# A change to a kernel

A Trainium2 kernel in Tile for eight cores. Each change is traced through the code before it is run; then its result is given, and at the end why.

## The inputs

From the reference program:

~~~python
kernel_name = 'mk_xattn_ffn_d1_seqx_r4_3fc444'
~~~

The reference program's inputs, by name, type and shape, before any split over the cores:

~~~text
x: bfloat16 [128, 128, 256]
ctx_1024: bfloat16 [128, 128, 256]
L0_xattn_Wq: bfloat16 [256, 256]
L0_xattn_Wk: bfloat16 [256, 256]
L0_xattn_Wv: bfloat16 [256, 256]
L0_xattn_lambda_q1: bfloat16 [8]
L0_xattn_lambda_q2: bfloat16 [8]
L0_xattn_lambda_k1: bfloat16 [8]
L0_xattn_lambda_k2: bfloat16 [8]
L0_ffn_gate_w: bfloat16 [16, 256]
L0_ffn_w_gate: bfloat16 [16, 256, 128]
L0_ffn_w_up: bfloat16 [16, 256, 128]
L0_ffn_w_down: bfloat16 [16, 128, 256]
L0_ffn_ws_gate: bfloat16 [256, 128]
L0_ffn_ws_up: bfloat16 [256, 128]
L0_ffn_ws_down: bfloat16 [128, 256]
~~~

## The kernel

This version passes the check below. Parts that the changes do not touch are left out, as marked.

~~~python
from collections import deque
import concourse.bass as bass
import concourse.tile as tile
from concourse import mybir
from concourse.replica_groups import CoreAddress, get_dma_mask_from_physical, logical_to_physical_core_id
BF = mybir.dt.bfloat16
F16 = mybir.dt.float16
F32 = mybir.dt.float32
U32 = mybir.dt.uint32
I32 = mybir.dt.int32
ACT = mybir.ActivationFunctionType
ALU = mybir.AluOpType
AX = mybir.AxisListType
P = 128
NB = 16
D = 256
NE = 16
GROUPS = [[2 * g, 2 * g + 1] for g in range(8)]
R_LO = 1e-30
CHUNKS = [list(range(0, 6)), list(range(6, 12)), list(range(12, 16))]
def input_shard_spec():
    s = ("core_a", "core_b", "hbm")
    return {"x": (s, None, None), "ctx_1024": (s, None, None)}
def to_rank0(arm):
    phys = logical_to_physical_core_id(arm.logical - arm.logical % 8, arm.pa.node_id)
    a = CoreAddress.from_physical(phys)
    return a.pnc, a.rid, get_dma_mask_from_physical(arm.pa.phys, phys)
def kernel(tc, ins, outs):
    nc = tc.nc
    out = outs[0]
    x_in, ctx_in = ins["x"], ins["ctx_1024"]
    from contextlib import ExitStack
    with ExitStack() as es:
        ET = mybir.EngineType
        es.enter_context(tc.manual_schedule(engines={ET.PE, ET.Activation, ET.DVE, ET.Pool, ET.SP}))
        cp = es.enter_context(tc.tile_pool(name="const", bufs=1))
        pp = es.enter_context(tc.tile_pool(name="persist", bufs=1))
        wk = es.enter_context(tc.tile_pool(name="work", bufs=2))
        es_att = ExitStack()
        dp = es.enter_context(tc.tile_pool(name="dram", bufs=1, space=bass.MemoryType.DRAM))
        ps_sc = es.enter_context(tc.tile_pool(name="ps_sc", bufs=3, space=bass.MemoryType.PSUM))
        ps_av = es.enter_context(tc.tile_pool(name="ps_av", bufs=2, space=bass.MemoryType.PSUM))
        ps_ms = es.enter_context(tc.tile_pool(name="ps_ms", bufs=3, space=bass.MemoryType.PSUM))
        ap_ = es_att.enter_context(tc.tile_pool(name="attn", bufs=1))
        wa = es_att.enter_context(tc.tile_pool(name="wattn", bufs=2))
        def ms(name, dt=F32, parts=P):
            return ps_ms.tile([parts, 512 if dt == F32 else 1024], dt, tag="ms", name=name)
        x_sb = pp.tile([P, NB, D], BF, name="x_sb")
        ctx_sb = ap_.tile([P, NB, D], BF, name="ctx_sb")
        wnat = {nm: ap_.tile([P, 2, D], BF, name="nat" + nm) for nm in ("Wq", "Wk", "Wv")}
        def ldx(gi, qx_, qc_):
            lo, hi = GROUPS[gi][0], GROUPS[gi][-1] + 1
            qx_.dma_start(x_sb[:, lo:hi, :], x_in[lo:hi].rearrange("b t d -> t b d"))
            qc_.dma_start(ctx_sb[:, lo:hi, :], ctx_in[lo:hi].rearrange("b t d -> t b d"))
        def ldw(nm, q):
            q.dma_start(wnat[nm][:], ins["L0_xattn_" + nm][:, :].rearrange("(c p) i -> p c i", p=P))
# ... lines 57 to 60 left out
        lv = ap_.tile([P, 4, 8], BF, name="lv")
# ... lines 62 to 65 left out
        gnat = ap_.tile([NE, D], BF, name="gnat")
        nc.sync.dma_start(gnat[:], ins["L0_ffn_gate_w"][:, :])
        wgu = [cp.tile([P, NE + 1, 2, P], BF, name=f"wgu{z}") for z in range(2)]
        wd = cp.tile([P, NE + 1, D], BF, name="wd")
        ones = cp.tile([P, P], BF, name="ones")
        nc.vector.memset(ones[:], 1.0)
        onesh = cp.tile([P, P], F16, name="onesh")
        nc.vector.memset(onesh[:], 1.0)
        ident = cp.tile([P, P], BF, name="ident")
        nc.gpsimd.affine_select(ident[:], ones[:], pattern=[[1, P]], compare_op=ALU.is_equal, fill=0.0, base=0, channel_multiplier=-1)
        identh = cp.tile([P, P], F16, name="identh")
        nc.gpsimd.affine_select(identh[:], onesh[:], pattern=[[1, P]], compare_op=ALU.is_equal, fill=0.0, base=0, channel_multiplier=-1)
        mh = cp.tile([P, 4], F32, name="mh")
        nc.vector.memset(mh[:], -0.5)
        Va = ap_.tile([P, 8, NE, 17], BF, name="Va")
        nc.vector.memset(Va[:, :, :, 16:17], 1.0)
        Qx = [pp.tile([P, 8, 2, 256], BF, name=f"Qx{i}") for i in range(2)]
        nc.vector.memset(Qx[0][:], 0.0)
        nc.gpsimd.memset(Qx[1][:], 0.0)
        su = cp.tile([P, P], BF, name="su")
        lti = cp.tile([NE, NE], BF, name="lti")
        io = cp.tile([P, NE], F32, name="io")
        iot = cp.tile([NE, 40], F32, name="iot")
        zt = cp.tile([P, D], F16, name="zt")
        jm = cp.tile([P, 8], F32, name="jm")
        WT = {}
        def wtrans(nm):
            wt = cp.tile([P, 2, D], BF, name="T" + nm)
            pt = ms("ptw", BF)
            for kk in range(2):
                for c in range(2):
                    nc.tensor.transpose(pt[:, kk * D + c * P:kk * D + (c + 1) * P], wnat[nm][:, c, kk * P:(kk + 1) * P], ident[:])
            if nm == "Wv":
                nc.vector.tensor_copy(wt[:].rearrange("p k d -> p (k d)"), pt[:, 0:512])
            else:
                nc.scalar.copy(
                    wt[:].rearrange("p k (g i j) -> p (k g) i j", i=8, j=8),
                    pt[:, 0:512].rearrange("p (g j i) -> p g i j", i=8, j=8))
            WT[nm] = wt
        def late_setup():
            nc.vector.memset(zt[:], 0.0)
            nc.gpsimd.affine_select(su[:], ones[:], pattern=[[1, P]], compare_op=ALU.is_gt, fill=0.0, base=0, channel_multiplier=-1)
            yield
            nc.gpsimd.affine_select(lti[:], ones[0:NE, 0:NE], pattern=[[1, NE]], compare_op=ALU.is_ge, fill=0.0, base=0, channel_multiplier=-1)
            nc.gpsimd.iota(io[:], pattern=[[1, NE]], base=0, channel_multiplier=0, allow_small_or_imprecise_dtypes=True)
            nc.gpsimd.iota(iot[:], pattern=[[P, 40]], base=0, channel_multiplier=0, allow_small_or_imprecise_dtypes=True)
            nc.vector.reduce_sum(jm[:], ident[:].rearrange("p (a j) -> p j a", j=8), axis=AX.X)
            yield
        def late_loads():
            for gi in range(3, len(GROUPS)):
                ldx(gi, nc.sync, nc.sync)
                yield from rest(3)
            for h in range(2):
                for z, nm in ((0, "w_gate"), (1, "w_up")):
                    yield from rest(3)
                    nc.sync.dma_start(wgu[z][:, 8 * h:8 * h + 8, :, :].rearrange("p e c m -> p e (c m)"), ins["L0_ffn_" + nm][8 * h:8 * h + 8].rearrange("e (p c) m -> p e (c m)", c=2))
                yield from rest(3)
                nc.sync.dma_start(wd[:, 8 * h:8 * h + 8, :], ins["L0_ffn_w_down"][8 * h:8 * h + 8].rearrange("e m h -> m e h"))
            yield from rest(2)
            nc.sync.dma_start(wgu[0][:, NE, :, :].rearrange("p c m -> p (c m)"), ins["L0_ffn_ws_gate"][:, :].rearrange("(p c) m -> p (c m)", c=2))
            nc.sync.dma_start(wgu[1][:, NE, :, :].rearrange("p c m -> p (c m)"), ins["L0_ffn_ws_up"][:, :].rearrange("(p c) m -> p (c m)", c=2))
            nc.sync.dma_start(wd[:, NE, :], ins["L0_ffn_ws_down"][:, :])
            for c2 in range(2):
                for q in range(3):
                    yield from rest(3)
                    nc.sync.dma_start(xsd[c2][9 * P * q:9 * P * (q + 1), :].rearrange("(p s) d -> p s d", p=P), zt[:].unsqueeze(1).to_broadcast([P, 9, D]))
        x1 = pp.tile([P, NB, D], F32, name="x1")
        xn2 = pp.tile([P, NB, D], F16, name="xn2")
        xn2T = pp.tile([P, 2, NB * P], F16, name="xn2T")
        ob = xn2[:].bitcast(BF)
        st1 = pp.tile([P, NB, 6], F32, name="st1")
        mv1 = pp.tile([P, NB, 2], F32, name="mv1")
        ve1 = pp.tile([P, NB], F32, name="ve1")
        nm1 = pp.tile([P, NB], F32, name="nm1")
        nm2 = pp.tile([P, NB], F32, name="nm2")
        rs1 = pp.tile([P, NB], F32, name="rs1")
        st2 = pp.tile([P, NB, 6], F32, name="st2")
        mv2 = pp.tile([P, NB, 2], F32, name="mv2")
        ve2 = pp.tile([P, NB], F32, name="ve2")
        rs2 = pp.tile([P, NB], F32, name="rs2")
        Rall = pp.tile([P, NB, 32], F32, name="Rall")
        lamn = cp.tile([P, 1], F32, name="lamn")
        gwT = cp.tile([P, 2, NE], BF, name="gwT")
        def small_setup():
            lp = ap_.tile([P, 2, 8], F32, name="lp")
            nc.vector.tensor_mul(lp[:, 0, :], lv[:, 0, :], lv[:, 1, :])
            nc.vector.tensor_mul(lp[:, 1, :], lv[:, 2, :], lv[:, 3, :])
            ls = ap_.tile([P, 2], F32, name="ls")
            nc.vector.reduce_sum(ls[:], lp[:], axis=AX.X)
            le = ap_.tile([P, 2], F32, name="le")
            nc.scalar.activation(le[:], ls[:], ACT.Exp)
            nc.vector.tensor_sub(lamn[:], le[:, 1:2], le[:, 0:1])
            nc.vector.tensor_scalar(lamn[:], lamn[:], -0.8, None, ALU.add)
            yield
            pt = ms("ptg", BF)
            for kk in range(2):
                nc.tensor.transpose(pt[:, kk * NE:(kk + 1) * NE], gnat[:].rearrange("p (d two) -> p two d", two=2)[:, kk, :], ident[0:NE, 0:NE])
            nc.vector.tensor_copy(gwT[:], pt[:, 0:2 * NE].rearrange("p (k e) -> p k e", k=2))
            yield
        G = {}
        live = [0]
        done = [-1]
        tail = [False]
        def acq(n=1):
            while live[0] + n > 3:
                yield
            live[0] += n
        def rel(n=1):
            live[0] -= n
        def rest(n):
            for _ in range(n):
                yield
        def prep(gi):
            grp = GROUPS[gi]
            n = len(grp)
            b0 = grp[0]
            gs = slice(b0, b0 + n)
            for b in grp:
                nc.vector.bn_stats(st1[:, b, :], x_sb[:, b, :])
# ... lines 185 to 189 left out
            xT = wa.tile([P, 2, n * P], F16, tag="xT", name="xT")
            cT = wa.tile([P, 2, n * P], BF, tag="cT", name="cT")
# ... lines 192 to 203 left out
            for b in grp:
                xn = wa.tile([P, D], F16, bufs=4, name="xn")
# ... lines 206 to 208 left out
            for h in range(0, n, 2):
                yield from acq()
                pt = ms("ptx", F16)
                for i in range(2):
                    for kk in range(2):
                        nc.tensor.transpose(pt[:, (kk * 2 + i) * P:(kk * 2 + i + 1) * P], xns[h + i][:, kk * P:(kk + 1) * P], identh[:])
                yield
                nc.vector.tensor_copy(xT[:, :, h * P:(h + 2) * P], pt[:, 0:512].rearrange("p (k t) -> p k t", k=2))
                rel()
                yield
            while done[0] < gi - 2:
                yield
            qx = Qx[gi % 2]
            QT = wa.tile([P, 2, n * P], BF, tag="QT", name="QT")
            KT = wa.tile([P, 2, n * P], BF, tag="KT", name="KT")
            for w, src, dst in ((WT["Wq"], xT, QT), (WT["Wk"], cT, KT)):
                for c in range(2):
                    yield from acq()
# ... lines 227 to 232 left out
                    yield
                if dst is QT:
                    for j in range(8):
                        nc.sync.dma_start(qx[bass.ds(j, 16, step=8), j, :, :], QT[bass.ds(j, 16, step=8), :, :])
            for h in range(0, n, 2):
                yield from acq()
                pv = ms("pv")
# ... lines 240 to 243 left out
                for i in range(2):
                    nc.scalar.copy(Va[:, (b0 + h + i) % 8, :, 0:16], pv[:, i * D:(i + 1) * D].rearrange("p (h d) -> p h d", d=16))
                rel()
                yield
# ... lines 248 to 250 left out
        def scores(b, c, rr):
            qx, KT, bi = G[b]
            if c == 0 and rr == 0:
                cur[b] = (wa.tile([P, 32, P], BF, name="E"), wa.tile([P, 32, 16], F32, name="A"))
            E = cur[b][0]
            scs = []
            for r in range(2):
                sc = ps_sc.tile([P, 512], F32, tag="sc", name="sc")
# ... lines 259 to 269 left out
        def avs(b, c, rr):
            E, A = cur[b]
            va = Va[:, b % 8]
            if rr == 0:
                avt[b, c] = ps_av.tile([P, 16, 17], F32, tag="av", name="av")
            av = avt[b, c]
            for s in [*range(4 * rr, 4 * rr + 4), *range(8 + 4 * rr, 12 + 4 * rr)]:
                nc.tensor.matmul(av[:, s, :], E[:, c * 16 + s, :], va[:, c * 8 + s // 2, :], start=True, stop=True)
        def norm(b, c):
            A = cur[b][1]
            av = avt.pop((b, c))
            cs = slice(c * 16, c * 16 + 16)
            nc.vector.reciprocal(Rall[:, b, cs], av[:, :, 16])
            nc.vector.tensor_tensor(A[:, cs, :], av[:, :, 0:16], Rall[:, b, cs].unsqueeze(2).to_broadcast([P, 16, 16]), ALU.mult)
        posted = [-1]
        def post(b):
            A = cur.pop(b)[1]
            Av = A[:].rearrange("p (h two) d -> p h two d", two=2)
            yield
            t1 = wa.tile([P, 16, 16], F32, name="t1")
            nc.vector.scalar_tensor_tensor(t1[:], Av[:, :, 1, :], lamn[:, 0:1], Av[:, :, 0, :], ALU.mult, ALU.add)
            yield
            (nc.vector if tail[0] else nc.gpsimd).tensor_tensor(x1[:, b, :], t1[:].rearrange("p h d -> p (h d)"), x_sb[:, b, :], ALU.add)
            yield
            yield
            nc.vector.bn_stats(st2[:, b, :], x1[:, b, :])
            nc.vector.bn_aggr(mv2[:, b, :], st2[:, b, :])
            nc.vector.tensor_scalar(ve2[:, b:b + 1], mv2[:, b, 1:2], 1e-5, None, ALU.add)
            yield
            nc.gpsimd.tensor_tensor(rs2[:, b:b + 1], ve2[:, b:b + 1], mh[:, 0:1], ALU.pow)
            yield
            yield
            nc.vector.scalar_tensor_tensor(nm2[:, b:b + 1], mv2[:, b, 0:1], -1.0, rs2[:, b:b + 1], ALU.mult, ALU.mult)
            nc.gpsimd.tensor_scalar(xn2[:, b, :], x1[:, b, :], rs2[:, b:b + 1], nm2[:, b:b + 1], ALU.mult, ALU.add)
            yield
            yield
            yield from acq()
            pt = ms("pt2", F16)
            for kk in range(2):
                nc.tensor.transpose(pt[:, kk * P:(kk + 1) * P], xn2[:, b, :].rearrange("p (d two) -> p two d", two=2)[:, kk, :], identh[:])
            yield
            nc.vector.tensor_copy(xn2T[:, :, b * P:(b + 1) * P], pt[:, 0:256].rearrange("p (k t) -> p k t", k=2))
            rel()
            posted[0] = b
            yield
        def slow_batch(i):
            one = lambda t: t[:, bass.ds(i, 1), :].rearrange("p a d -> p (a d)")
            sw = lambda shape, dt, name: wa.tile(shape, dt, bufs=1, name="slow_" + name)
# ... lines 318 to 333 left out
            for kk in range(2):
                nc.tensor.matmul(pv[:, 0:D], cTs[:, kk, :], WT["Wv"][:, kk, :], start=(kk == 0), stop=(kk == 1))
            va = sw([P, NE, 17], BF, "va")
            nc.vector.memset(va[:], 1.0)
            nc.vector.tensor_copy(va[:, :, 0:16], pv[:, 0:D].rearrange("p (h d) -> p h d", d=16))
            qm = sw([P, 8, 2, P], BF, "qm")
            for j in range(8):
                nc.vector.tensor_scalar(qm[:, j], QTs[:], jm[:, j:j + 1], None, ALU.mult)
            A = wk.tile([P, 32, 16], F32, tag="sil", name="slow_A")
            for c in range(2):
                for r in range(4):
                    lo, s0, j0 = 64 * (r // 2), c * 16 + r * 4, 4 * (r % 2)
                    sc = ms("slow_sc")
                    for j in range(4):
                        nc.tensor.matmul(sc[:, j * P:(j + 1) * P], qm[lo:lo + 64, j0 + j, c, :], KTs[lo:lo + 64, c, :], start=True, stop=True)
                    scv = sc[:].rearrange("p (j k) -> p j k", j=4)
                    mx = sw([P, 4], F32, "mx")
                    nc.vector.reduce_max(mx[:], scv, axis=AX.X)
                    df = wk.tile([P, 4, P], F32, tag="sila", bufs=1, name="slow_df")
                    nc.vector.tensor_tensor(df[:], scv, mx[:].unsqueeze(2).to_broadcast([P, 4, P]), ALU.subtract)
                    e = sw([P, 4, P], BF, "e")
                    nc.scalar.activation(e[:], df[:], ACT.Exp, scale=0.35355339059327373)
                    pt = ms("slow_et", BF)
                    for j in range(4):
                        nc.tensor.transpose(pt[:, j * P:(j + 1) * P], e[:, j, :], ident[:])
                    eT = sw([P, 4, P], BF, "eT")
                    nc.vector.tensor_copy(eT[:].rearrange("p j t -> p (j t)"), pt[:, 0:512])
                    av = ms("slow_av")
# ... lines 362 to 386 left out
        def guard(ci):
# ... lines 388 to 391 left out
            R = Rall[:, b0:b0 + nb, :].rearrange("p b s -> p (b s)")
            gd = pp.tile([P, 4], F32, name=f"gd{ci}")
            okb = pp.tile([P, 1], BF, name=f"okb{ci}")
# ... lines 395 to 404 left out
            fl = pp.tile([1, 1], I32, name=f"fl{ci}")
# ... lines 406 to 417 left out
        fin_b = set()
        def gate(ci):
            bs = CHUNKS[ci]
            nb = len(bs)
            L = pp.tile([P, nb, NE], F32, name=f"L{ci}")
            M8 = pp.tile([P, nb, 8], F32, name=f"M8{ci}")
            I8 = pp.tile([P, nb, 8], U32, name=f"I8{ci}")
# ... lines 425 to 441 left out
            If = pp.tile([P, nb, 2], F32, name=f"If{ci}")
            nc.vector.tensor_copy(If[:], I8[:, :, 0:2])
            m1 = pp.tile([P, nb, NE], BF, name=f"m1{ci}")
            m2 = pp.tile([P, nb, NE], BF, name=f"m2{ci}")
# ... lines 446 to 449 left out
            sg = pp.tile([P, nb, 2], F32, name=f"sg{ci}")
# ... lines 451 to 453 left out
        def weights(ci):
            sg, M8 = G["w", ci], G["M8", ci]
            nb = len(CHUNKS[ci])
            nc.vector.tensor_scalar(sg[:], M8[:, :, 0:2], -1.0, 80.0, ALU.mult, ALU.min)
            yield
            nc.scalar.activation(sg[:], sg[:], ACT.Exp)
            yield
            nc.vector.tensor_scalar(sg[:], sg[:], 1.0, None, ALU.add)
            nc.vector.reciprocal(sg[:], sg[:])
            sm = pp.tile([P, nb], F32, name=f"sm{ci}")
            nc.vector.tensor_tensor(sm[:], sg[:, :, 0], sg[:, :, 1], ALU.add)
            yield
            nc.vector.tensor_scalar(sm[:], sm[:], 1e-20, None, ALU.add)
            nc.vector.reciprocal(sm[:], sm[:])
            nc.vector.scalar_tensor_tensor(sg[:], sm[:].unsqueeze(2).to_broadcast([P, nb, 2]), 2.5, sg[:], ALU.mult, ALU.mult)
            yield
        def act_h(pg, pu, n, h):
            if tail[0]:
                s = wk.tile([P, 512], BF, tag="sil", name="sil")
                nc.scalar.activation(s[:, 0:n], pg, ACT.Silu)
                yield
                nc.vector.tensor_tensor(h, s[:, 0:n], pu, ALU.mult)
            else:
                s = wk.tile([P, 512], F32, tag="sil", name="th")
                nc.scalar.activation(s[:, 0:n], pg, ACT.Tanh, scale=0.5)
                yield
                a = wk.tile([P, 512], F32, tag="sila", bufs=1, name="sila")
                nc.vector.scalar_tensor_tensor(a[:, 0:n], s[:, 0:n], 1.0, pg, ALU.add, ALU.mult)
                nc.vector.scalar_tensor_tensor(h, a[:, 0:n], 0.5, pu, ALU.mult, ALU.mult)
        def shared(ci, hsh):
            bs = CHUNKS[ci]
            for i in range(0, len(bs), 4):
                n = min(4, len(bs) - i) * P
                t0 = bs[i] * P
                yield from acq(2)
                pg, pu = ms("pg"), ms("pu")
                for pz, z in ((pg, 0), (pu, 1)):
                    for kk in range(2):
                        nc.tensor.matmul(pz[:, 0:n], wgu[z][:, NE, kk, :], xn2T[:, kk, t0:t0 + n], start=(kk == 0), stop=(kk == 1))
                yield
                yield from act_h(pg[:, 0:n], pu[:, 0:n], n, hsh[:, i * P:i * P + n])
                rel(2)
                yield
        TM = 2 * 6 + 15
        xsd, yd = [], []
        for ci in range(2):
            xsd.append(dp.tile([TM * P, D], F16, name=f"xsd{ci}"))
            yd.append(dp.tile([TM * P, D], BF, name=f"yd{ci}"))
        def par(gens, width):
            act = []
            gens = deque(gens)
            while gens or act:
                if gens and len(act) < width:
                    act.append(gens.popleft())
                for g in list(act):
                    if next(g, "end") == "end":
                        act.remove(g)
                yield
        def tiles(ci, t0, n, xs, et, yv):
            yield from acq()
            pt = ms("pxs", F16)
            for i in range(n):
                for kk in range(2):
                    nc.tensor.transpose(pt[:, kk * 512 + i * P:kk * 512 + (i + 1) * P], xs[:, t0 + i, :].rearrange("p (d two) -> p two d", two=2)[:, kk, :], identh[:])
            yield
            xsT = wk.tile([P, 2, 512], F16, name="xsT")
            nc.vector.tensor_copy(xsT[:, :, 0:n * P], pt[:].rearrange("p (k t) -> p k t", k=2)[:, :, 0:n * P])
            rel()
            yield
            yield from acq(2)
            ev = []
            for i in range(n):
                ev.append(nc.values_load(et[0:1, t0 + i:t0 + i + 1], engines=[ET.PE], min_val=0, max_val=NE - 1, skip_runtime_bounds_check_because="clamped to 15 by the min above and a count of true comparisons is never negative"))
            pg, pu = ms("pg"), ms("pu")
            for pz, z in ((pg, 0), (pu, 1)):
                for i in range(n):
                    for kk in range(2):
                        nc.tensor.matmul(pz[:, i * P:(i + 1) * P], wgu[z][:, bass.ds(ev[i], 1), kk, :].rearrange("p a m -> p (a m)"), xsT[:, kk, i * P:(i + 1) * P], start=(kk == 0), stop=(kk == 1))
                yield
            h = wk.tile([P, 512], BF, name="h")
            yield from act_h(pg[:, 0:n * P], pu[:, 0:n * P], n * P, h[:, 0:n * P])
            rel(2)
            yield
            Y = wk.tile([P, 4, D], BF, name="Y")
            for i in range(0, n, 2):
                m = min(2, n - i)
                yield from acq()
                py = ms("py")
                for q in range(m):
                    nc.tensor.matmul(py[:, q * D:(q + 1) * D], h[:, (i + q) * P:(i + q + 1) * P], wd[:, bass.ds(ev[i + q], 1), :].rearrange("p a h -> p (a h)"), start=True, stop=True)
                yield
                nc.scalar.copy(Y[:, i:i + m, :], py[:, 0:m * D].rearrange("p (s d) -> p s d", d=D))
                rel()
            nc.sync.dma_start(yv[:, t0:t0 + n, :], Y[:, 0:n, :])
            yield
        def comb(ci, i, b, slu, hsh):
            sg = G["w", ci]
            Yg = wk.tile([P, 2, D], BF, bufs=4, name="Yg")
            dg = wk.tile([P, 2, P], BF, bufs=4, name="dg")
            for k in range(2):
                nc.gpsimd.indirect_dma_start(Yg[:, k, :], None, yd[ci][:], bass.IndirectOffsetOnAxis(slu[:, k, i:i + 1], 0))
                nc.gpsimd.tensor_scalar(dg[:, k, :], ident[:], sg[:, i, k:k + 1], None, ALU.mult)
                yield
            yield from rest(3 if tail[0] else 6)
            yield from acq()
            po = ms("po")
            nc.tensor.matmul(po[:, 0:D], hsh[:, i * P:(i + 1) * P], wd[:, NE, :], start=True, stop=False)
            for k in range(2):
                nc.tensor.matmul(po[:, 0:D], dg[:, k, :], Yg[:, k, :], start=False, stop=(k == 1))
            yield
            nc.vector.tensor_tensor(ob[:, b, :], po[:, 0:D], x1[:, b, :], ALU.add)
            fin_b.add(b)
            rel()
            yield
        def sparse(ci):
            bs = CHUNKS[ci]
            nb = len(bs)
            T = 2 * nb + 15
            yield from gate(ci)
            m1, m2 = G["m", ci]
            M = pp.tile([P, nb, NE], BF, name=f"M{ci}")
            nc.vector.tensor_tensor(M[:], m1[:], m2[:], ALU.add)
            yield
            yield from acq()
# ... lines 578 to 581 left out
            md = pp.tile([NE, P], I32, name=f"md{ci}")
# ... lines 583 to 585 left out
            nt = pp.tile([NE, P], BF, name=f"nt{ci}")
# ... lines 587 to 589 left out
            pr = ms("pr")
            nc.tensor.matmul(pr[:, 0:nb * NE], su[:], M[:].rearrange("p b e -> p (b e)"), start=True, stop=False)
            for i in range(nb - 1):
                nc.tensor.matmul(pr[:, (i + 1) * NE:nb * NE].rearrange("p (b e) -> p b e", e=NE), ones[:], M[:, i:i + 1, :].to_broadcast([P, nb - 1 - i, NE]), start=False, stop=False)
            nc.tensor.matmul(pr[:, 0:nb * NE].rearrange("p (b e) -> p b e", e=NE), nt[:], su[0:NE, 0:NE].unsqueeze(1).to_broadcast([NE, nb, NE]), start=False, stop=True)
            pcum = ms("pcum", parts=NE)
            nc.tensor.matmul(pcum[:, 0:T], lti[:], nt[:, 0:T], start=True, stop=True)
            yield
            prv = pr[:, 0:nb * NE].rearrange("p (b e) -> p b e", e=NE)
            sl = pp.tile([P, 2, nb], F32, name=f"sl{ci}")
            tmps = []
            for k, m in enumerate((m1, m2)):
                tmp = wk.tile([P, 6, NE], F32, name="tmp")
                nc.vector.tensor_tensor(tmp[:, 0:nb, :], m[:], prv, ALU.mult)
                tmps.append(tmp)
            cm = pp.tile([NE, T], BF, name=f"cm{ci}")
            nc.vector.tensor_tensor(cm[:], pcum[:, 0:T], iot[:, 0:T], ALU.is_le)
# ... lines 607 to 609 left out
            slu = pp.tile([P, 2, nb], U32, name=f"slu{ci}")
# ... lines 611 to 616 left out
            et = pp.tile([1, T], I32, name=f"et{ci}")
            nc.vector.tensor_scalar(et[:], pe[0:1, 0:T], 15.0, None, ALU.min)
            rel()
            hsh = pp.tile([P, nb * P], BF, name=f"hsh{ci}")
            def scat():
                sct = []
                for i, b in enumerate(bs):
                    for k in range(2):
                        ins_ = nc.gpsimd.indirect_dma_start(xsd[ci][:], bass.IndirectOffsetOnAxis(slu[:, k, i:i + 1], 0), xn2[:, b, :], None)
                        for o in sct:
                            tc.declare_no_dep(getattr(ins_, "ins", ins_), getattr(o, "ins", o), reason="every scatter of a chunk writes slots of its own")
                        sct.append(ins_)
                        yield
                        if not tail[0]:
                            yield
                yield from rest(3 if tail[0] else 6)
            def rest_of():
                yield from weights(ci)
                yield from shared(ci, hsh)
            yield from par([scat(), rest_of()], 2)
            xs = wk.tile([P, TM, D], F16, bufs=1, tag="xs", name="xs")
            xv = xsd[ci][0:T * P, :].rearrange("(s p) d -> p s d", p=P)
            for lo in range(0, T, 9):
                hi = min(T, lo + 9)
                nc.sync.dma_start(xs[:, lo:hi, :], xv[:, lo:hi, :])
            yield from rest(3 if tail[0] else 6)
            yv = yd[ci][0:T * P, :].rearrange("(s p) d -> p s d", p=P)
            yield from par([tiles(ci, t0, min(4, T - t0), xs, et, yv) for t0 in range(0, T, 4)], 2)
            yield from rest(3 if tail[0] else 6)
            yield from par([comb(ci, i, b, slu, hsh) for i, b in enumerate(bs)], 4)
        def dense(ci):
            bs = CHUNKS[ci]
            nb = len(bs)
            yield from gate(ci)
            yield from weights(ci)
            tail[0] = True
            m1, m2 = G["m", ci]
            sg = G["w", ci]
            route = pp.tile([P, nb, NE], BF, name="route")
            r2 = pp.tile([P, nb, NE], BF, name="r2")
            for m, k, d in ((m1, 0, route), (m2, 1, r2)):
                nc.vector.tensor_tensor(d[:], m[:], sg[:, :, k:k + 1].to_broadcast([P, nb, NE]), ALU.mult)
            nc.vector.tensor_tensor(route[:], route[:], r2[:], ALU.add)
            yield from acq()
            prt = ms("prt", BF, parts=NE)
            for i in range(nb):
                nc.tensor.transpose(prt[:, i * P:(i + 1) * P], route[:, i, :], ident[:])
            rT = pp.tile([NE, nb * P], BF, name="rT")
            nc.vector.tensor_copy(rT[:], prt[:, 0:nb * P])
            rel()
            rD = dp.tile([NE, nb * P], BF, name="rD")
            nc.sync.dma_start(rD[:], rT[:])
            rBs = [Qx[(len(GROUPS) + hf) % 2][:].rearrange("p j c t -> p (j c t)").rearrange("p (e t) -> p e t", e=NE) for hf in range(2)]
            for hf in range(2):
                for q in range(2):
                    nc.sync.dma_start(rBs[hf][:, 8 * q:8 * q + 8, :], rD[8 * q:8 * q + 8, hf * 256:(hf + 1) * 256].unsqueeze(0).to_broadcast([P, 8, 256]))
            yield
            plan = [(hf, es_) for hf in range(nb // 2) for es_ in [[NE]] + [[2 * q, 2 * q + 1] for q in range(8)]]
            pos = {}
            def fin_down(hf, es_, h2):
                if es_[0] == NE:
                    pos[hf] = ps_av.tile([P, 2, D], F32, tag="av", name="po")
                po = pos[hf]
                for t in range(2):
                    for q, e in enumerate(es_):
                        nc.tensor.matmul(po[:, t, :], h2[:, q * 256 + t * P:q * 256 + (t + 1) * P], wd[:, e, :], start=(es_[0] == NE and t == 0), stop=(e == NE - 1 and t == 1))
                if es_[-1] == NE - 1:
                    for t in range(2):
                        b = bs[2 * hf + t]
                        nc.vector.tensor_tensor(ob[:, b, :], po[:, t, :], x1[:, b, :], ALU.add)
                        fin_b.add(b)
            pend = deque()
            for hf, es_ in plan:
                t0 = bs[2 * hf] * P
                gu = [ps_sc.tile([P, 512], F32, tag="sc", name="gu") for _ in range(2)]
                n = len(es_) * 256
                for z in range(2):
                    for q, e in enumerate(es_):
                        for kk in range(2):
                            nc.tensor.matmul(gu[z][:, q * 256:(q + 1) * 256], wgu[z][:, e, kk, :], xn2T[:, kk, t0:t0 + 256], start=(kk == 0), stop=(kk == 1))
                if pend:
                    fin_down(*pend.popleft())
                h2 = wk.tile([P, 512], BF, bufs=3, name="h2")
                s = wk.tile([P, 512], BF, tag="sil", name="sil")
                nc.scalar.activation(s[:, 0:n], gu[0][:, 0:n], ACT.Silu)
                if es_[0] < NE:
                    hh = wk.tile([P, 512], BF, name="hh")
                    nc.vector.tensor_tensor(hh[:], s[:], gu[1][:], ALU.mult)
                    nc.vector.tensor_tensor(h2[:].rearrange("p (e t) -> p e t", e=2), hh[:].rearrange("p (e t) -> p e t", e=2), rBs[hf][:, es_[0]:es_[0] + 2, :], ALU.mult)
                else:
                    nc.vector.tensor_tensor(h2[:, 0:n], s[:, 0:n], gu[1][:, 0:n], ALU.mult)
                pend.append((hf, es_, h2))
                yield
            while pend:
                fin_down(*pend.popleft())
        def run(g):
            for _ in g:
                pass
        posts, bg = [], []
        pgens = [prep(gi) for gi in range(1, len(GROUPS))]
        def rnd():
            for g in list(posts):
                if next(g, "end") == "end":
                    posts.remove(g)
            for g in pgens[:2]:
                if next(g, "end") == "end":
                    pgens.remove(g)
            for g in list(bg):
                if next(g, "end") == "end":
                    bg.remove(g)
        cur_g = [0]
        rn = [0]
        def dummy(n, src=None):
            for i in range(n):
                nc.tensor.matmul(warm[:, 0:P], ones[:], ones[:], start=True, stop=True)
        warm = ms("warm")
        live[0] += 1
        dummy(28)
        p0 = prep(0)
        for _ in range(3):
            next(p0)
        for nm in ("Wq", "Wk", "Wv"):
            wtrans(nm)
        for _ in p0:
            dummy(5)
        for _ in range(9):
            next(pgens[0])
            dummy(5)
        live[0] -= 1
        prev = prev2 = None
        bg += [late_setup(), small_setup(), late_loads()]
        for gi, grp in enumerate(GROUPS):
            cur_g[0] = gi
            while grp[-1] not in G:
                rnd()
            for b in grp:
                for c in range(2):
# ... lines 754 to 763 left out
                    prev, prev2 = (b, c), prev
                for ci, ch in enumerate(CHUNKS[:2]):
                    if b == ch[-1]:
                        bg.append(sparse(ci))
            done[0] = gi
        norm(*prev2)
        for rr in range(2):
            avs(prev[0], prev[1], rr)
        norm(*prev)
        posts.append(post(prev[0]))
        bg.insert(0, dense(2))
        while 2 not in guarded:
            rnd()
        es_att.close()
        fin = es.enter_context(tc.tile_pool(name="fin", bufs=1))
        pid0 = nc.sync.partition_id()
        ov = out[:, :, :].rearrange("(r b) t d -> t r b d", r=8)
        pieces = [(0, 6), (6, 6), (12, 2), (14, 2)]
        evs = [fin.tile([P, 8, nb, D], BF, name=f"ev{b0}") for b0, nb in pieces]
        def send(k, cc):
            b0, nb = pieces[k]
            ev = evs[k]
            for arm in tc.SwitchCoreId([ET.Pool]):
                pid, rid, mask = to_rank0(arm)
                r = arm.logical % 8
                cc.remote_dma(ev[:, r].rearrange("p b d -> p (b d)"), ob[:, b0:b0 + nb, :].rearrange("p b d -> p (b d)"), remote_sem=cc.sems[k], pid=pid, routing_id=rid, dma_engine_mask=mask)
                if r == 0:
                    cc.wait_inc(cc.sems[k], 4 * 16 + 4 * 8, acquire=[ev[:]])
            with tc.If(pid0 < 1):
                for i in range(nb):
                    nc.sync.dma_start(ov[:, :, b0 + i, :], ev[:, :, i, :])
        with tc.collective(replica_groups=[list(range(8))], shared_outs=[ev[:] for ev in evs], sems=len(pieces)) as cc:
            k = 0
            while posts or bg or k < len(pieces):
                rnd()
                while k < len(pieces) and all(b in fin_b for b in range(pieces[k][0], sum(pieces[k]))):
                    send(k, cc)
                    k += 1
~~~

## The check

Each version is built for the chip and then run in the instruction-level simulator with its race detector on. The run must end, and the outputs must be finite and agree with the reference within bounds. A version can fail by a data race, a semaphore race, a deadlock, NaN or inf, wrong values, a read of memory that it has not written, or a refusal by the build. The simulator fills memory that was never written with NaN and refuses most reads of bytes that still belong to an earlier tile. Tile gives a tile its slot at its first write; tiles of one tag take their slots in the order in which the code first writes them, while other ready work may be reordered; a deadlock over slots is found when the kernel is built.

## Change 1, to the kernel above

~~~diff
--- before.py
+++ after.py
@@ -17,7 +17,7 @@
 NE = 16
 GROUPS = [[2 * g, 2 * g + 1] for g in range(8)]
 R_LO = 1e-30
-CHUNKS = [list(range(0, 6)), list(range(6, 12)), list(range(12, 16))]
+CHUNKS = [list(range(0, 8)), list(range(8, 13)), list(range(13, 16))]
 def input_shard_spec():
     s = ("core_a", "core_b", "hbm")
     return {"x": (s, None, None), "ctx_1024": (s, None, None)}
@@ -79,9 +79,10 @@
         nc.vector.memset(mh[:], -0.5)
         Va = ap_.tile([P, 8, NE, 17], BF, name="Va")
         nc.vector.memset(Va[:, :, :, 16:17], 1.0)
-        Qx = [pp.tile([P, 8, 2, 256], BF, name=f"Qx{i}") for i in range(2)]
+        Qx = [pp.tile([P, 8, 2, 256], BF, name=f"Qx{i}") for i in range(3)]
         nc.vector.memset(Qx[0][:], 0.0)
         nc.gpsimd.memset(Qx[1][:], 0.0)
+        nc.vector.memset(Qx[2][:], 0.0)
         su = cp.tile([P, P], BF, name="su")
         lti = cp.tile([NE, NE], BF, name="lti")
         io = cp.tile([P, NE], F32, name="io")
@@ -126,9 +127,10 @@
             nc.sync.dma_start(wgu[1][:, NE, :, :].rearrange("p c m -> p (c m)"), ins["L0_ffn_ws_up"][:, :].rearrange("(p c) m -> p (c m)", c=2))
             nc.sync.dma_start(wd[:, NE, :], ins["L0_ffn_ws_down"][:, :])
             for c2 in range(2):
-                for q in range(3):
+                for q in range(0, TMs[c2], 8):
                     yield from rest(3)
-                    nc.sync.dma_start(xsd[c2][9 * P * q:9 * P * (q + 1), :].rearrange("(p s) d -> p s d", p=P), zt[:].unsqueeze(1).to_broadcast([P, 9, D]))
+                    n = min(8, TMs[c2] - q)
+                    nc.sync.dma_start(xsd[c2][P * q:P * (q + n), :].rearrange("(p s) d -> p s d", p=P), zt[:].unsqueeze(1).to_broadcast([P, n, D]))
         x1 = pp.tile([P, NB, D], F32, name="x1")
         xn2 = pp.tile([P, NB, D], F16, name="xn2")
         xn2T = pp.tile([P, 2, NB * P], F16, name="xn2T")
@@ -172,6 +174,11 @@
             live[0] += n
         def rel(n=1):
             live[0] -= n
+        slots = {"t": 2, "c": 4}
+        def take(k):
+            while slots[k] == 0:
+                yield
+            slots[k] -= 1
         def rest(n):
             for _ in range(n):
                 yield
@@ -216,11 +223,11 @@
                 nc.vector.tensor_copy(xT[:, :, h * P:(h + 2) * P], pt[:, 0:512].rearrange("p (k t) -> p k t", k=2))
                 rel()
                 yield
-            while done[0] < gi - 2:
-                yield
-            qx = Qx[gi % 2]
+            while done[0] < gi - 3:
+                yield
+            qx = Qx[gi % 3]
             QT = wa.tile([P, 2, n * P], BF, tag="QT", name="QT")
-            KT = wa.tile([P, 2, n * P], BF, tag="KT", name="KT")
+            KT = wa.tile([P, 2, n * P], BF, bufs=3, tag="KT", name="KT")
             for w, src, dst in ((WT["Wq"], xT, QT), (WT["Wk"], cT, KT)):
                 for c in range(2):
                     yield from acq()
@@ -233,7 +240,7 @@
                     yield
                 if dst is QT:
                     for j in range(8):
-                        nc.sync.dma_start(qx[bass.ds(j, 16, step=8), j, :, :], QT[bass.ds(j, 16, step=8), :, :])
+                        (nc.scalar if gi == 0 and j % 2 else nc.sync).dma_start(qx[bass.ds(j, 16, step=8), j, :, :], QT[bass.ds(j, 16, step=8), :, :])
             for h in range(0, n, 2):
                 yield from acq()
                 pv = ms("pv")
@@ -336,16 +343,16 @@
             va = sw([P, NE, 17], BF, "va")
             nc.vector.memset(va[:], 1.0)
             nc.vector.tensor_copy(va[:, :, 0:16], pv[:, 0:D].rearrange("p (h d) -> p h d", d=16))
-            qm = sw([P, 8, 2, P], BF, "qm")
-            for j in range(8):
-                nc.vector.tensor_scalar(qm[:, j], QTs[:], jm[:, j:j + 1], None, ALU.mult)
             A = wk.tile([P, 32, 16], F32, tag="sil", name="slow_A")
             for c in range(2):
                 for r in range(4):
                     lo, s0, j0 = 64 * (r // 2), c * 16 + r * 4, 4 * (r % 2)
                     sc = ms("slow_sc")
+                    qm = sw([P, 4, P], BF, "qm")
                     for j in range(4):
-                        nc.tensor.matmul(sc[:, j * P:(j + 1) * P], qm[lo:lo + 64, j0 + j, c, :], KTs[lo:lo + 64, c, :], start=True, stop=True)
+                        nc.vector.tensor_scalar(qm[:, j], QTs[:, c, :], jm[:, j0 + j:j0 + j + 1], None, ALU.mult)
+                    for j in range(4):
+                        nc.tensor.matmul(sc[:, j * P:(j + 1) * P], qm[lo:lo + 64, j, :], KTs[lo:lo + 64, c, :], start=True, stop=True)
                     scv = sc[:].rearrange("p (j k) -> p j k", j=4)
                     mx = sw([P, 4], F32, "mx")
                     nc.vector.reduce_max(mx[:], scv, axis=AX.X)
@@ -494,11 +501,11 @@
                 yield from act_h(pg[:, 0:n], pu[:, 0:n], n, hsh[:, i * P:i * P + n])
                 rel(2)
                 yield
-        TM = 2 * 6 + 15
+        TMs = [2 * len(c) + 15 for c in CHUNKS[:2]]
         xsd, yd = [], []
         for ci in range(2):
-            xsd.append(dp.tile([TM * P, D], F16, name=f"xsd{ci}"))
-            yd.append(dp.tile([TM * P, D], BF, name=f"yd{ci}"))
+            xsd.append(dp.tile([TMs[ci] * P, D], F16, name=f"xsd{ci}"))
+            yd.append(dp.tile([TMs[ci] * P, D], BF, name=f"yd{ci}"))
         def par(gens, width):
             act = []
             gens = deque(gens)
@@ -510,11 +517,12 @@
                         act.remove(g)
                 yield
         def tiles(ci, t0, n, xs, et, yv):
+            yield from take("t")
             yield from acq()
             pt = ms("pxs", F16)
             for i in range(n):
                 for kk in range(2):
-                    nc.tensor.transpose(pt[:, kk * 512 + i * P:kk * 512 + (i + 1) * P], xs[:, t0 + i, :].rearrange("p (d two) -> p two d", two=2)[:, kk, :], identh[:])
+                    nc.tensor.transpose(pt[:, kk * 512 + i * P:kk * 512 + (i + 1) * P], xs[:, t0 % 8 + i, :].rearrange("p (d two) -> p two d", two=2)[:, kk, :], identh[:])
             yield
             xsT = wk.tile([P, 2, 512], F16, name="xsT")
             nc.vector.tensor_copy(xsT[:, :, 0:n * P], pt[:].rearrange("p (k t) -> p k t", k=2)[:, :, 0:n * P])
@@ -545,14 +553,16 @@
                 nc.scalar.copy(Y[:, i:i + m, :], py[:, 0:m * D].rearrange("p (s d) -> p s d", d=D))
                 rel()
             nc.sync.dma_start(yv[:, t0:t0 + n, :], Y[:, 0:n, :])
+            slots["t"] += 1
             yield
         def comb(ci, i, b, slu, hsh):
             sg = G["w", ci]
+            yield from take("c")
             Yg = wk.tile([P, 2, D], BF, bufs=4, name="Yg")
             dg = wk.tile([P, 2, P], BF, bufs=4, name="dg")
             for k in range(2):
                 nc.gpsimd.indirect_dma_start(Yg[:, k, :], None, yd[ci][:], bass.IndirectOffsetOnAxis(slu[:, k, i:i + 1], 0))
-                nc.gpsimd.tensor_scalar(dg[:, k, :], ident[:], sg[:, i, k:k + 1], None, ALU.mult)
+                nc.vector.tensor_scalar(dg[:, k, :], ident[:], sg[:, i, k:k + 1], None, ALU.mult)
                 yield
             yield from rest(3 if tail[0] else 6)
             yield from acq()
@@ -563,6 +573,7 @@
             yield
             nc.vector.tensor_tensor(ob[:, b, :], po[:, 0:D], x1[:, b, :], ALU.add)
             fin_b.add(b)
+            slots["c"] += 1
             rel()
             yield
         def sparse(ci):
@@ -599,7 +610,7 @@
             sl = pp.tile([P, 2, nb], F32, name=f"sl{ci}")
             tmps = []
             for k, m in enumerate((m1, m2)):
-                tmp = wk.tile([P, 6, NE], F32, name="tmp")
+                tmp = wk.tile([P, 8, NE], F32, name="tmp")
                 nc.vector.tensor_tensor(tmp[:, 0:nb, :], m[:], prv, ALU.mult)
                 tmps.append(tmp)
             cm = pp.tile([NE, T], BF, name=f"cm{ci}")
@@ -634,14 +645,16 @@
                 yield from weights(ci)
                 yield from shared(ci, hsh)
             yield from par([scat(), rest_of()], 2)
-            xs = wk.tile([P, TM, D], F16, bufs=1, tag="xs", name="xs")
             xv = xsd[ci][0:T * P, :].rearrange("(s p) d -> p s d", p=P)
-            for lo in range(0, T, 9):
-                hi = min(T, lo + 9)
-                nc.sync.dma_start(xs[:, lo:hi, :], xv[:, lo:hi, :])
+            xss = []
+            for lo in range(0, T, 8):
+                hi = min(T, lo + 8)
+                xs = wk.tile([P, 8, D], F16, bufs=4, tag="xs", name="xs")
+                nc.sync.dma_start(xs[:, 0:hi - lo, :], xv[:, lo:hi, :])
+                xss.append(xs)
             yield from rest(3 if tail[0] else 6)
             yv = yd[ci][0:T * P, :].rearrange("(s p) d -> p s d", p=P)
-            yield from par([tiles(ci, t0, min(4, T - t0), xs, et, yv) for t0 in range(0, T, 4)], 2)
+            yield from par([tiles(ci, t0, min(4, T - t0), xss[t0 // 8], et, yv) for t0 in range(0, T, 4)], 2)
             yield from rest(3 if tail[0] else 6)
             yield from par([comb(ci, i, b, slu, hsh) for i, b in enumerate(bs)], 4)
         def dense(ci):
@@ -666,49 +679,42 @@
             rel()
             rD = dp.tile([NE, nb * P], BF, name="rD")
             nc.sync.dma_start(rD[:], rT[:])
-            rBs = [Qx[(len(GROUPS) + hf) % 2][:].rearrange("p j c t -> p (j c t)").rearrange("p (e t) -> p e t", e=NE) for hf in range(2)]
+            N = nb * P
+            rBs = [q[:].rearrange("p j c t -> p (j c t)")[:, 0:8 * N].rearrange("p (e t) -> p e t", e=8) for q in Qx[:2]]
             for hf in range(2):
-                for q in range(2):
-                    nc.sync.dma_start(rBs[hf][:, 8 * q:8 * q + 8, :], rD[8 * q:8 * q + 8, hf * 256:(hf + 1) * 256].unsqueeze(0).to_broadcast([P, 8, 256]))
-            yield
-            plan = [(hf, es_) for hf in range(nb // 2) for es_ in [[NE]] + [[2 * q, 2 * q + 1] for q in range(8)]]
-            pos = {}
-            def fin_down(hf, es_, h2):
-                if es_[0] == NE:
-                    pos[hf] = ps_av.tile([P, 2, D], F32, tag="av", name="po")
-                po = pos[hf]
-                for t in range(2):
-                    for q, e in enumerate(es_):
-                        nc.tensor.matmul(po[:, t, :], h2[:, q * 256 + t * P:q * 256 + (t + 1) * P], wd[:, e, :], start=(es_[0] == NE and t == 0), stop=(e == NE - 1 and t == 1))
-                if es_[-1] == NE - 1:
-                    for t in range(2):
-                        b = bs[2 * hf + t]
-                        nc.vector.tensor_tensor(ob[:, b, :], po[:, t, :], x1[:, b, :], ALU.add)
-                        fin_b.add(b)
+                nc.sync.dma_start(rBs[hf], rD[8 * hf:8 * hf + 8, :].unsqueeze(0).to_broadcast([P, 8, N]))
+            yield
+            t0 = bs[0] * P
+            pos = []
+            def fin_down(e, h2):
+                if e == NE:
+                    for _ in range(2):
+                        pos.append(ps_av.tile([P, 2, D], F32, tag="av", name="po"))
+                for t in range(nb):
+                    nc.tensor.matmul(pos[t // 2][:, t % 2, :], h2[:, t * P:(t + 1) * P], wd[:, e, :], start=(e == NE and t % 2 == 0), stop=(e == NE - 1 and (t % 2 == 1 or t == nb - 1)))
             pend = deque()
-            for hf, es_ in plan:
-                t0 = bs[2 * hf] * P
+            for e in [NE, *range(NE)]:
                 gu = [ps_sc.tile([P, 512], F32, tag="sc", name="gu") for _ in range(2)]
-                n = len(es_) * 256
                 for z in range(2):
-                    for q, e in enumerate(es_):
-                        for kk in range(2):
-                            nc.tensor.matmul(gu[z][:, q * 256:(q + 1) * 256], wgu[z][:, e, kk, :], xn2T[:, kk, t0:t0 + 256], start=(kk == 0), stop=(kk == 1))
-                if pend:
+                    for kk in range(2):
+                        nc.tensor.matmul(gu[z][:, 0:N], wgu[z][:, e, kk, :], xn2T[:, kk, t0:t0 + N], start=(kk == 0), stop=(kk == 1))
+                if len(pend) == 2:
                     fin_down(*pend.popleft())
-                h2 = wk.tile([P, 512], BF, bufs=3, name="h2")
+                h2 = wk.tile([P, N], BF, bufs=3, name="h2")
                 s = wk.tile([P, 512], BF, tag="sil", name="sil")
-                nc.scalar.activation(s[:, 0:n], gu[0][:, 0:n], ACT.Silu)
-                if es_[0] < NE:
-                    hh = wk.tile([P, 512], BF, name="hh")
-                    nc.vector.tensor_tensor(hh[:], s[:], gu[1][:], ALU.mult)
-                    nc.vector.tensor_tensor(h2[:].rearrange("p (e t) -> p e t", e=2), hh[:].rearrange("p (e t) -> p e t", e=2), rBs[hf][:, es_[0]:es_[0] + 2, :], ALU.mult)
+                nc.scalar.activation(s[:, 0:N], gu[0][:, 0:N], ACT.Silu)
+                if e < NE:
+                    nc.vector.tensor_tensor(h2[:], s[:, 0:N], gu[1][:, 0:N], ALU.mult)
+                    nc.vector.tensor_tensor(h2[:], h2[:], rBs[e // 8][:, e % 8, :], ALU.mult)
                 else:
-                    nc.vector.tensor_tensor(h2[:, 0:n], s[:, 0:n], gu[1][:, 0:n], ALU.mult)
-                pend.append((hf, es_, h2))
+                    nc.vector.tensor_tensor(h2[:], s[:, 0:N], gu[1][:, 0:N], ALU.mult)
+                pend.append((e, h2))
                 yield
             while pend:
                 fin_down(*pend.popleft())
+            for t, b in enumerate(bs):
+                nc.vector.tensor_tensor(ob[:, b, :], pos[t // 2][:, t % 2, :], x1[:, b, :], ALU.add)
+                fin_b.add(b)
         def run(g):
             for _ in g:
                 pass
@@ -739,9 +745,9 @@
             wtrans(nm)
         for _ in p0:
             dummy(5)
-        for _ in range(9):
+        for _ in range(6):
             next(pgens[0])
-            dummy(5)
+        dummy(30)
         live[0] -= 1
         prev = prev2 = None
         bg += [late_setup(), small_setup(), late_loads()]
@@ -771,31 +777,32 @@
             avs(prev[0], prev[1], rr)
         norm(*prev)
         posts.append(post(prev[0]))
-        bg.insert(0, dense(2))
+        bg.append(dense(2))
         while 2 not in guarded:
             rnd()
         es_att.close()
         fin = es.enter_context(tc.tile_pool(name="fin", bufs=1))
         pid0 = nc.sync.partition_id()
         ov = out[:, :, :].rearrange("(r b) t d -> t r b d", r=8)
-        pieces = [(0, 6), (6, 6), (12, 2), (14, 2)]
-        evs = [fin.tile([P, 8, nb, D], BF, name=f"ev{b0}") for b0, nb in pieces]
+        pieces = [[(0, 8)], [(8, 5)], [(13, 2), (15, 1)]]
+        evs = {b0: fin.tile([P, 8, nb, D], BF, name=f"ev{b0}")[:] for b0, nb in ((0, 8), (8, 5), (15, 1))}
+        evs[13] = Qx[2][:].rearrange("p j c t -> p (j c t)").rearrange("p (r b d) -> p r b d", r=8, b=2)
         def send(k, cc):
-            b0, nb = pieces[k]
-            ev = evs[k]
             for arm in tc.SwitchCoreId([ET.Pool]):
                 pid, rid, mask = to_rank0(arm)
                 r = arm.logical % 8
-                cc.remote_dma(ev[:, r].rearrange("p b d -> p (b d)"), ob[:, b0:b0 + nb, :].rearrange("p b d -> p (b d)"), remote_sem=cc.sems[k], pid=pid, routing_id=rid, dma_engine_mask=mask)
+                for b0, nb in pieces[k]:
+                    cc.remote_dma(evs[b0][:, r].rearrange("p b d -> p (b d)"), ob[:, b0:b0 + nb, :].rearrange("p b d -> p (b d)"), remote_sem=cc.sems[k], pid=pid, routing_id=rid, dma_engine_mask=mask)
                 if r == 0:
-                    cc.wait_inc(cc.sems[k], 4 * 16 + 4 * 8, acquire=[ev[:]])
+                    cc.wait_inc(cc.sems[k], len(pieces[k]) * (4 * 16 + 4 * 8), acquire=[evs[b0] for b0, _ in pieces[k]])
             with tc.If(pid0 < 1):
-                for i in range(nb):
-                    nc.sync.dma_start(ov[:, :, b0 + i, :], ev[:, :, i, :])
-        with tc.collective(replica_groups=[list(range(8))], shared_outs=[ev[:] for ev in evs], sems=len(pieces)) as cc:
+                for b0, nb in pieces[k]:
+                    for i in range(nb):
+                        nc.sync.dma_start(ov[:, :, b0 + i, :], evs[b0][:, :, i, :])
+        with tc.collective(replica_groups=[list(range(8))], shared_outs=[*evs.values()], sems=len(pieces)) as cc:
             k = 0
             while posts or bg or k < len(pieces):
                 rnd()
-                while k < len(pieces) and all(b in fin_b for b in range(pieces[k][0], sum(pieces[k]))):
+                while k < len(pieces) and all(b in fin_b for b0, nb in pieces[k] for b in range(b0, b0 + nb)):
                     send(k, cc)
                     k += 1
~~~

### Trace

1. Hunks in order.
 - `CHUNKS` becomes 8, 5 and 3 batches.
 - A third `Qx[2]`, zeroed on VectorE.
 - The zeroing of `xsd` goes by 8 rows of `TMs[c2]`.
 - `slots`/`take` are new build-time counters.
 - `prep` waits for `gi - 3`, uses `Qx[gi % 3]`, and gives `KT` three buffers.
 - Half of group 0's `qx` copies go to the ACT queue.
 - `slow_batch` builds `qm` per (c, r).
 - `TMs` sizes `xsd` and `yd`.
 - `tiles` takes "t" and reads `xs` at `t0 % 8`; `comb` takes "c" and builds `dg` on VectorE.
 - `tmp` has 8 rows.
 - `xs` becomes tiles of 8 rows, four buffers.
 - `dense` runs one expert at a time over N = 384.
 - The warm-up has 6 steps and `dummy(30)`.
 - `dense(2)` is appended instead of put first.
 - `pieces` are groups; `evs[13]` is a view of `Qx[2]`; the wait count scales.

2. Sizes of the sparse chunks. nb = 8 gives T = 31 and nb = 5 gives T = 25, matching `TMs = [31, 25]`. `iot` has 40 columns. `pr[:, 0:nb * NE]` is 128 columns, `pcum` 31. `shared` runs i = 0 and 4: n = 512, 512 for chunk 0, and 512, 128 for chunk 1; `hsh` holds nb·128. `tmp[:, 0:nb, :]` fits 8 rows. `md` and `nt` are [16, 128], wider than T. All fit.

3. Zeroing. For c2 = 0, q = 0, 8, 16, 24 with n = 8, 8, 8, 7 covers 31·128 rows; for c2 = 1, n = 8, 8, 8, 1 covers 25·128. Are these emitted before the scatters? `late_loads` counts 15 + 18 + 2 + 12 = 47 rounds to the end of `xsd[0]`, against 44 before, while `sparse(0)` now starts two batches later and passes `gate` first. `xsd[1]` ends at 59 rounds against 53, and its scatter starts a batch later. `TMs` is bound before the generator reaches that line.

4. `xs` indices. T = 31: loads of 8, 8, 8, 7 rows; t0 = 28 uses `xss[3]`, rows 4 to 6, all loaded. A middle trip, t0 = 12, uses `xss[1]` rows 4 to 7. T = 25: t0 = 24, n = 1, reads row 0 of a one-row load. No unwritten row is read.

5. Rotation of `Qx`, `KT`, `Va`. `while done[0] < gi - 3` holds prep(3) until group 0's scores are emitted; it then writes `Qx[0]` and the `KT` slot of group 0. prep(7) waits for group 4 and writes `Qx[1]`. Only the diagonal blocks are written, so the zeros stay, and `nc.vector.memset(Qx[2][:], 0.0)` precedes the first copies. `Va` index (b0+h+i) % 8 returns after four groups: group gi overwrites gi−4, whose lagging `avs` are emitted during gi−3. `QT` keeps two buffers: with `pgens[:2]` only p and p+1 run, so p+1 reuses the slot of the finished p−1.

6. The ACT-queue DMA for gi = 0 is a plain copy; the Trainium skill's DMA page makes ACT an HWDGE issuer like SP. Source `QT` and destination `qx` are tiles, so their waits are generated.

7. `slow_batch`: `qm[:, j]` is [P, 128] from `QTs[:, c, :]` times `jm[:, j0 + j]`; the old index was `j0 + j, c`. The matmul reads the same values. One buffer is rewritten after the previous matmuls, which are emitted first. Values match.

8. `take`. "t" is returned after the Y store is emitted, so at most two `tiles` in both chunks hold `xsT`, `h`, `Y` (two buffers each). "c" is returned after the reader of `po`, later than the matmuls on `dg` and `Yg` (four buffers). Holders wait only in `acq`, and no one keeps a `live` count while taking another, so emission does not stall. `dg` on VectorE has an SBUF bf16 input and an fp32 pointer scalar; legal.

9. Could chunk 1's `xs` loads wait on SP for chunk 0 transposes emitted later? Chunk 1's four tiles take chunk 0's four slots. If emitted while chunk 0 still has t0 = 24 and 28 to come, the fourth load blocks SP. PE stops if a Y store behind that load is needed: the copy into t0 = 16's `Y` needs t0 = 8's store. So this cycle needs the loads to be emitted before the second wave's stores. Chunk 0 spends 32 rounds in `scat`, 6 resting and about 10 per wave; chunk 1 starts five batches later and spends 20 in `scat`. The number of `rnd()` per batch is in the left-out loop body. With 8, the loads come near the third wave, after those stores. Not settled by printed lines, and it stays a risk. The former single `xs` tile had the same kind of dependence, with a larger gap.

10. `dense`. N = 384. `rBs` views take 8·384 = 3072 of 4096 elements of `Qx[0]`, `Qx[1]`; their last readers are scores of groups 6 and 7, emitted already. Each DMA fills experts 8hf..8hf+7, and `rBs[e // 8][:, e % 8, :]` reads them. `gu` has three slots: expert k's second tile takes the slot of k−1's first, whose Silu is emitted. `pend` keeps two, and the third `h2` buffer serves the new one.

11. Accumulation in `pos`. Bank 0: start at t = 0 for `e == NE`; t = 1 comes without start and finds clear bits. The Trainium skill's PSUM page says start clears bits over the bank and a later matmul overwrites where clear. Bank 1: t = 2 starts. Both add experts 0 to 15 and are read after the last `fin_down`. The two `av` slots suffice, as attention's `av` tiles are all emitted before.

12. The tag "sil" with two buffers is shared by `act_h`, which yields between write and read, and `dense`. Two pending `act_h` plus a `dense` write would cycle between ACT and DVE. `act_h` runs under `acq(2)` with a limit of 3, so only one is pending. Round r: s1 by `tiles`, s2 by `dense`; round r+1: s1 is read first, then `dense` takes a slot whose reader is already emitted. Closed by `while live[0] + n > 3`.

13. SBUF in the tail, bytes: const 31348; persist about 79234; work 42240 (`xs` 16384, `h2` 2304); `fin` 32768 + 20480 + 4096 = 57344. Sum about 210166 of about 212,800. The former version comes to about 210230 by the same count (less `Qx[2]`, more `fin` and `hh`), so unseen small tiles weigh alike. In attention: 152822 + 16272 (attn) + 33792 (wattn) + 3632 visible slow tiles = 206518, leaving about 6,300 for unseen ones. Growth against before is about 6 KB. Likely fits; not fully formed.

14. Sending. `evs[13]` is 8·2·256 = 4096 elements, exactly `Qx[2]`, last read by group 5, not used by `rBs`, and listed in `shared_outs`. Piece 2 sends two DMAs per core on one semaphore; the wait is 2·96 = 192, the full count of both, so an intermediate mixture cannot satisfy it. Pieces cover 0–7, 8–12, 13–14, 15. Output stores use matching `b0 + i`.

15. Warm-up: six `next` calls instead of nine only emit less early; `while grp[-1] not in G` finishes the rest. `warm` stays counted until `live[0] -= 1`.

16. No certain fault was found. The riskiest new access is the remote write into `Qx[2]`, closed by `shared_outs=[*evs.values()]` and the `gi % 3` assignment. What is left open is the emission order of chunk 1's `xs` loads (deadlock) and the attention-phase space. The forecast is a pass.

Verdict before the run: it passes the check (chance of passing: 69 in 100).

### Result

The version deadlocked.

~~~text
concourse.bass_interp.DeadlockException: Deadlock detected!
Tile xs_3714 (needed by I-3715, InstDMACopy from kernel.py::653) is waiting for a slot of tag 'xs' (without tag= or offset=, a tile's tag is its name) of pool 'work' (bufs=4); all of that tag's slots are held by xs_3008, xs_3010, xs_3710, xs_3712.
Tile Y_3954 (needed by I-3980, InstTensorCopy from kernel.py::553) is waiting for a slot of tag 'Y' (without tag= or offset=, a tile's tag is its name) of pool 'work' (bufs=2); all of that tag's slots are held by Y_3732, Y_3805.
Tile py_3981 (needed by I-3982, InstMatmult from kernel.py::551) is waiting for a slot of tag 'ms' of pool 'ps_ms' (bufs=3); all of that tag's slots are held by pg_3944, pu_3945, py_3955.
If the tiles on a line above must be live at the same time, raise bufs= for their tag or give some of them another tag.
Core 0, ins I-3717, InstDMACopy from kernel.py::653 deadlocked waiting for instruction I-3715, InstDMACopy from kernel.py::653 to start in instruction I-3717
Core 0, ins I-3780, InstDMACopy from kernel.py::555 deadlocked waiting for instruction I-3717, InstDMACopy from kernel.py::653 to start in instruction I-3780
Core 0, ins I-3866, InstDMACopy from kernel.py::555 deadlocked waiting for instruction I-3780, InstDMACopy from kernel.py::555 to start in instruction I-3866
Core 0, ins I-3983, InstMatmult from kernel.py::551 deadlocked waiting for instruction I-3982, InstMatmult from kernel.py::551 to start in instruction I-3983
Core 0, ins I-3986, InstMatmult from kernel.py::700 deadlocked waiting for instruction I-3983, InstMatmult from kernel.py::551 to start in instruction I-3986
Core 0, ins I-3987, InstMatmult from kernel.py::700 deadlocked waiting for instruction I-3986, InstMatmult from kernel.py::700 to start in instruction I-3987
Core 0, ins I-3988, InstMatmult from kernel.py::700 deadlocked waiting for instruction I-3987, InstMatmult from kernel.py::700 to start in instruction I-3988
[cut]
~~~

## Trying a fix

Step 9 found this fault: I-3715 and I-3717 of line 653 are chunk 1 loads, stuck behind slots that likely chunk 0's xs_3008 and xs_3010 hold, and they block the Y stores I-3780 and I-3866. A repair must count "xs" slots before each load.

~~~diff
--- before.py
+++ after.py
@@ -175,5 +175,6 @@
         def rel(n=1):
             live[0] -= n
-        slots = {"t": 2, "c": 4}
+        slots = {"t": 2, "c": 4, "x": 4}
+        left = {}
         def take(k):
             while slots[k] == 0:
@@ -524,4 +525,7 @@
                 for kk in range(2):
                     nc.tensor.transpose(pt[:, kk * 512 + i * P:kk * 512 + (i + 1) * P], xs[:, t0 % 8 + i, :].rearrange("p (d two) -> p two d", two=2)[:, kk, :], identh[:])
+            left[ci, t0 // 8] -= 1
+            if left[ci, t0 // 8] == 0:
+                slots["x"] += 1
             yield
             xsT = wk.tile([P, 2, 512], F16, name="xsT")
@@ -650,4 +654,6 @@
             for lo in range(0, T, 8):
                 hi = min(T, lo + 8)
+                yield from take("x")
+                left[ci, lo // 8] = (hi - lo + 3) // 4
                 xs = wk.tile([P, 8, D], F16, bufs=4, tag="xs", name="xs")
                 nc.sync.dma_start(xs[:, 0:hi - lo, :], xv[:, lo:hi, :])
~~~

A load is now emitted only once fewer than four "xs" tiles have transposes still to be emitted, so its slot wait points backwards and no Y store gets caught behind it. Chunk 0 takes its four counts in one step, so the chunks cannot each hold part and stall. No space is added. The open risk is a second fault in the dense, send or SBUF changes that the deadlock hid. Chance of passing: 82 in 100.

The patched version passed the check.

The pass confirms that holding each "xs" load back at build time removes the cycle; the patched version was not run on a chip. The patch cures the fault; what it changes besides is that a chunk 1 load may be emitted later. The "must" in "A repair must count" is too strong: enough slots for both chunks' loads would break the same cycle, if SBUF had room for them. The "likely" can go: xs_3710, xs_3712 and xs_3714 are chunk 1's first three tiles, so xs_3008 and xs_3010 are chunk 0's last two. "no Y store gets caught behind it" is too wide: a later store still queues behind a waiting load, but that load then waits only for transposes already emitted.

## Why change 1 failed

The deciding rule comes from the code and the message: a slot returns only after its last reader, and a manually ordered queue, here SP, cannot pass a blocked instruction. A slot wait may point to a reader emitted later only if nothing that reader needs stands behind the wait on its queue. Here the transposes of chunk 0's third tile stand on PE behind I-3982 and I-3983, which wait through the `Y` and "ms" slots for stores that stand on SP behind the load. Letting every slot wait point to readers emitted earlier, as the patch does for `xs`, is one sure way to exclude this. The kernel before the change had no such count either: its single `xs` tile was likely protected only by the round distance between two chunks of six batches.

On a chip. The build stops while the instructions are being ordered, so no program exists and nothing reaches a chip.

The trace in hindsight. Step 9 named the right edges and left them as "Not settled by printed lines, and it stays a risk"; step 16 still forecast a pass, with an assumed 8 `rnd()` per batch as the only timing behind it.

Two printed facts weighed against that. `CHUNKS` puts chunk 1 only five batches behind a chunk 0 that grew to 31 rows and eight `tiles` generators, and `bufs=4` is exactly chunk 0's tile count, so each chunk 1 load has to wait for transposes of chunk 0. The round estimate also left out that `take("t")` gives the generators of both chunks two turns between them, and that `acq` makes them and `shared` compete for three "ms" slots, which can lengthen chunk 0's waves.

Step 9 tied the cycle to the fourth load; the message blames the third. Its estimate that the loads come "after those stores" is false of this build: I-3715 and I-3717 stand on SP ahead of the Y stores I-3780 and I-3866. Step 8's "emission does not stall" is true of the generators, but settles nothing about instructions on ordered queues. Its claim that at most two `tiles` hold `Y` is false of slots: `slots["t"] += 1` runs when the store is emitted, not when it has run, and the message shows both `Y` slots held while a third tile waits. The patched version leaves that count alone: a wait for a store emitted earlier is harmless once no load ahead of that store waits for later work. What the `xs` loads lacked was a count of the same kind, given back where the last transposes are emitted.

To carry over. When two overlapping generators share a rotating tag and their loads and stores sit on one manually ordered DMA queue, check whether a load waiting for the other's slot can be emitted before the instructions that release it, and ahead of stores that those instructions need.
